# A change to a kernel

A Trainium2 kernel in raw Bass. Each change is traced through the code before it is run; then its result is given, and at the end why.

## The inputs

From the reference program:

~~~python
kernel_name = 'mk_decoder_preln_d2_seqx_r4_004f61'
~~~

The reference program's inputs, by name, type and shape:

~~~text
x: float32 [32, 100, 256]
ctx_768: float32 [32, 361, 192]
mask_BxS2_bk0: bool [32, 361]
mask_1x1xSxS2_bk0: bool [1, 1, 100, 361]
L0_attn_w_qkv: float32 [256, 768]
L0_attn_w_proj: float32 [256, 256]
L0_xattn_ln_x_g: float32 [192]
L0_xattn_ln_x_b: float32 [192]
L0_xattn_ln_l_g: float32 [256]
L0_xattn_ln_l_b: float32 [256]
L0_xattn_qn_g: float32 [64]
L0_xattn_kn_g: float32 [64]
L0_xattn_Wq: float32 [256, 256]
L0_xattn_Wkv: float32 [512, 192]
L0_xattn_Wlkv: float32 [512, 256]
L0_xattn_Wo: float32 [256, 256]
L0_xattn_bo: float32 [256]
L0_ffn_in_proj_w: float32 [768, 256]
L0_ffn_in_proj_b: float32 [768]
L0_ffn_out_proj_w: float32 [256, 256]
L0_ffn_out_proj_b: float32 [256]
L0_ffn_gate_w: float32 [8, 256]
L0_ffn_gate_b: float32 [8]
L0_ffn_expert_w: float32 [8, 256, 256]
L0_ffn_expert_b: float32 [8, 256]
L0_ffn_ln1_w: float32 [256]
L0_ffn_ln1_b: float32 [256]
L0_ffn_ln2_w: float32 [256]
L0_ffn_ln2_b: float32 [256]
L1_attn_wq: float32 [256, 256]
L1_attn_bq: float32 [256]
L1_attn_wk: float32 [256, 256]
L1_attn_bk: float32 [256]
L1_attn_wv: float32 [256, 256]
L1_attn_bv: float32 [256]
L1_attn_wo: float32 [256, 256]
L1_attn_bo: float32 [256]
L1_attn_w1: float32 [16, 256]
L1_attn_b1: float32 [256]
L1_attn_w2: float32 [256, 16]
L1_attn_b2: float32 [16]
L1_attn_hadamard: float32 [8, 8]
L1_attn_rot: float32 [16, 8, 3]
L1_xattn_ln_gamma: float32 [256]
L1_xattn_ln_beta: float32 [256]
L1_xattn_Wq: float32 [256, 1024]
L1_xattn_Wkv: float32 [192, 2048]
L1_xattn_Wo: float32 [1024, 256]
L1_xattn_bo: float32 [256]
L1_ffn_shared_w1: float32 [1024, 256]
L1_ffn_shared_w2: float32 [256, 1024]
L1_ffn_experts_w1: float32 [8, 1024, 256]
L1_ffn_experts_w2: float32 [8, 256, 1024]
L1_ffn_gate_w: float32 [8, 256]
~~~

## The kernel

This version passes the check below. Parts that the changes do not touch are left out, as marked.

~~~python
from contextlib import ExitStack
import numpy as np
import concourse.bass as bass
from concourse import mybir
ALU = mybir.AluOpType
ACT = mybir.ActivationFunctionType
AX = mybir.AxisListType
F32 = mybir.dt.float32
BF16 = mybir.dt.bfloat16
U8 = mybir.dt.uint8
I32 = mybir.dt.int32
B, S, D = 32, 100, 256
P = 128
DC = D // P
CTX, CD = 361, 192
NH, HD = 16, 16
ROWS = 32
RG = P // ROWS
XH, XD = 4, 64
WH, WD = 16, 64
WI = WH * WD
WM = WI // P
NE = 8
HID = 4 * D
HM = HID // P
LANES = 2
PAIRS = B // LANES
BANK = 512
BANKS = 8 // LANES
MASKED = -1e30
CTX_TILES = [(0, P), (P, P), (2 * P, CTX - 2 * P)]
NT = len(CTX_TILES)
CTX_CHUNKS = [(0, P), (P, CD - P)]
QT = NH // RG
# ... lines 35 to 37 left out
def head_at(r, e, c):
    return 2 * RG * c + 2 * r + e
def semaphores(nc, ctx, phase, names):
    return Fields(**{n: ctx.enter_context(nc.semaphore(f"{phase}_{n}")) for n in names.split()})
def buffers(nc, ctx, phase, **shapes):
    return Fields(**{n: ctx.enter_context(nc.sbuf_tensor(f"{phase}_{n}", s, F32)) for n, s in shapes.items()})
def lanes_of(eng, pair):
    return [(lane, eng.snap(pair * LANES + lane), eng.snap(pair * LANES + lane + 1)) for lane in range(LANES)]
# ... lines 46 to 49 left out
def norm_stats(nc, dve, m, lanes, rows):
    for lane, b, n in lanes:
        nc.vector.bn_stats(m.stats[:, lane, :], rows(lane, b)).then_inc(m.done.stats, 1)
    dve.wait_ge(m.done.stats, lanes[-1][2])
    nc.vector.memset(m.hold[:, :], 0.0)
    for lane, b, n in lanes:
        nc.vector.bn_aggr(m.meanvar[:, lane, :], m.stats[:, lane, :]).then_inc(m.done.meanvar, 1)
# ... lines 57 to 64 left out
def turn(nc, g, out, rows, chunks):
    for c in range(chunks):
        last = nc.tensor.transpose(out[:, c * S:(c + 1) * S], rows[:, c * P:(c + 1) * P], g.ident[0:S, 0:S])
    return last
# ... lines 69 to 76 left out
        m1 = norm_of(nc, ctx, name + "_ln")
# ... lines 78 to 86 left out
        bank = lambda lane, k: g.psum[:, lane * BANKS + k, :]
        banks = lambda lane, a, b: g.psum[:, lane * BANKS + a:lane * BANKS + b, :]
# ... lines 89 to 366 left out
    for lane, b, n in lanes:
# ... lines 368 to 372 left out
    for lane, b, n in lanes:
        dve.wait_ge(z.cmp, n)
        nc.vector.tensor_tensor(u.equal[:, lane, :, :], u.equal[:, lane, :, :], g.before[:, :, :], ALU.mult).then_inc(z.ties, 1)
    for lane, b, n in lanes:
        dve.wait_ge(z.ties, n)
        nc.vector.tensor_tensor(u.above[:, lane, :, :], u.above[:, lane, :, :], u.equal[:, lane, :, :], ALU.add).then_inc(z.behind, 1)
    for lane, b, n in lanes:
        dve.wait_ge(z.behind, n)
        nc.vector.reduce_sum(u.rank[:, lane, :], u.above[:, lane, :, :], AX.X).then_inc(z.rank, 1)
def normed_cross_phase(nc, g, w, ctx_in):
    KT = NT + 1
    KEYS = NT * P + S
    PAD = (CTX, NT * P)
    width = [P] * NT + [S]
    with ExitStack() as ctx:
# ... lines 388 to 400 left out
        t.heads, t.headsT = t.y, t.qT
        bias = ctx.enter_context(nc.sbuf_tensor("cross_bias", [B, KEYS], BF16))
        pick = ctx.enter_context(nc.sbuf_tensor("cross_pick", [B, LANES, S], BF16))
        m1, m2 = norm_of(nc, ctx, "cross_ln"), norm_of(nc, ctx, "cross_ln_l")
        bank = lambda lane, k: g.psum[:, lane * BANKS + k, :]
        banks = lambda lane, a, b: g.psum[:, lane * BANKS + a:lane * BANKS + b, :]
# ... lines 407 to 555 left out
        def _(dve):
# ... lines 557 to 562 left out
            with dve.Fori(0, PAIRS) as pair:
# ... lines 564 to 629 left out
                for lane, b, n in lanes:
                    dve.wait_ge(s.rowsum, n)
                    o = bank(lane, 0)[0:S, 0:XH * (XD + 1)].rearrange("s (h d) -> s h d", d=XD + 1)
                    nc.vector.tensor_tensor(t.heads[:, lane, :].rearrange("s (h d) -> s h d", d=XD), o[:, :, 0:XD],
                                            t.rowsum[:, lane, :].unsqueeze(2).broadcast_to([S, XH, XD]), ALU.mult).then_inc(s.heads, 1)
                for lane, b, n in lanes:
                    dve.wait_ge(s.proj_ready, n)
                    nc.vector.tensor_tensor(g.x[:, b, :], g.x[:, b, :], bank(lane, 2)[0:S, 0:D], ALU.add)
TWO_PI_HI = float(np.float32(6.28125))
# ... lines 639 to 664 stand in the diff
            nc.gpsimd.memset(t.sin[:, :, :], 0.0).then_inc(s.filled, 1)
            with pool.Fori(0, PAIRS) as pair:
                for lane, b, n in lanes_of(pool, pair):
                    norm_root(nc, pool, g, m1, lane, n)
# ... lines 669 to 741 stand in the diff
            act.wait_ge(s.angle, 1)
            nc.scalar.activation(t.sin[:, 0:NQ // 2, :], t.angle[:, :, :], ACT.Sin).then_inc(s.sine, 1)
# ... lines 744 to 770 stand in the diff
            nc.vector.tensor_scalar(t.turns[:, :, :], w.rot[:, :, :], 0.25 / np.pi, None, ALU.mult).then_inc(s.turns, 1)
            dve.wait_ge(s.turns, 1)
            nc.vector.tensor_copy(whole[:, :, :], t.turns[:, :, :]).then_inc(s.whole_i, 1)
            dve.wait_ge(s.whole_i, 1)
            nc.vector.tensor_copy(t.turns[:, :, :], whole[:, :, :]).then_inc(s.whole, 1)
            nc.vector.tensor_scalar(t.near[:, :, :], w.rot[:, :, :], 0.5, None, ALU.mult).then_inc(s.whole, 1)
            dve.wait_ge(s.whole, 2)
            nc.vector.scalar_tensor_tensor(t.near[:, :, :], t.turns[:, :, :], -TWO_PI_HI, t.near[:, :, :], ALU.mult, ALU.add).then_inc(s.near, 1)
            dve.wait_ge(s.near, 1)
            nc.vector.scalar_tensor_tensor(t.near[:, :, :], t.turns[:, :, :], -TWO_PI_LO, t.near[:, :, :], ALU.mult, ALU.add).then_inc(s.near, 1)
            dve.wait_ge(s.near, 2)
            nc.vector.tensor_scalar(t.angle[:, :, :], t.near[:, :, :], PI_BELOW, -PI_BELOW, ALU.min, ALU.max).then_inc(s.angle, 1)
            dve.wait_ge(s.angle, 1)
            nc.vector.scalar_tensor_tensor(t.size[:, :, :], t.angle[:, :, :], -1.0, t.angle[:, :, :], ALU.mult, ALU.max).then_inc(s.size, 1)
            dve.wait_ge(s.size, 1)
            nc.vector.tensor_scalar(t.size[:, :, :], t.size[:, :, :], -1.0, float(np.pi / 2), ALU.mult, ALU.add).then_inc(s.size, 1)
            for e in range(2):
# ... lines 788 to 862 stand in the diff
KM = WM
MADE = [("k", 0), ("k", 1), ("k", 2), ("k", 3), ("y", 0), ("k", 4), ("k", 5), ("k", 6), ("k", 7), ("q", 0), ("q", 1)] + [
    ("v", 2 * j + half) for j in range(len(WIDE_TILES)) for half in range(2)]
# ... lines 866 to 868 left out
def wide_cross_phase(nc, g, w, ctxT_in):
    TMAX = WIDE_TILES[0][1]
    with ExitStack() as ctx:
# ... lines 872 to 879 left out
        bias = ctx.enter_context(nc.sbuf_tensor("wide_bias", [S, CTX], BF16))
        m1 = norm_of(nc, ctx, "wide_ln")
        scores = lambda i: g.psum[0:S, i % 2 * ITEM:(i % 2 + 1) * ITEM, 0:CTX]
        turned, out_bank, make_bank = lambda j: g.psum[:, 4 + j, :], g.psum[:, 6, :], g.psum[:, 7, :]
# ... lines 884 to 894 left out
        FIRST = (0, 0, 1, 1)
# ... lines 896 to 913 left out
        def _(pe):
# ... lines 915 to 918 left out
            def make(batch, u):
                lane, b, n, pairs = batch
# ... lines 921 to 943 left out
            def score(batch, i):
                lane, b, n, pairs = batch
# ... lines 946 to 950 left out
                for j in range(ITEM):
                    h = i * ITEM + j
                    rows = slice(WD * (h % 2), WD * (h % 2 + 1))
                    last = nc.tensor.matmul(scores(i)[:, j, :], t.qT[rows, lane, h // 2, :], t.kT[rows, lane, h // 2, :], start=False, stop=True)
                last.then_inc(a[i].scores_ready, 1)
            def heads_out(batch, i):
                lane, b, n, pairs = batch
# ... lines 958 to 1016 left out
        def keep(eng, copy, scaled, batch, u):
            lane, b, n, pairs = batch
            kind, i = MADE[u]
            eng.wait_ge(made[u], n)
            if kind == "y":
                for c in range(DC):
                    last = nc.scalar.activation(t.yT[:, lane, c, :], make_bank[:, c * S:(c + 1) * S], ACT.Identity,
                                                bias=w.ln[:, DC + c:DC + c + 1], scale=w.ln[:, c:c + 1])
# ... lines 1025 to 1028 left out
            else:
                kw, heads = WIDE_TILES[i // 2][1], slice(i % 2 * WH // 2, (i % 2 + 1) * WH // 2)
# ... lines 1031 to 1033 left out
        def _(act):
# ... lines 1035 to 1044 left out
            def run(batch, after):
                lane, b, n, pairs = batch
                for i in range(ITEMS):
                    end = i == ITEMS - 1
                    if not end:
                        weigh(batch, i + 1)
                    elif after:
                        weigh(after, 0)
                    if 2 * i < BETWEEN:
                        keep_by_act(after, 2 * i)
                    elif end:
                        keep_by_act(after, BETWEEN)
                    act.wait_ge(a[i].turned_ready, n)
                    nc.scalar.copy(t.probsT[:, i % 2, 0, :], turned(0)[0:TMAX, 0:NT * S]).then_inc(a[i].probsT_act, 1)
                    if 2 * i < BETWEEN:
                        keep_by_act(after, 2 * i + 1)
                    elif end:
                        keep_by_act(after, BETWEEN + 1)
                keep_by_act(after, BETWEEN + 2)
                act.wait_ge(s.headsT_ready, n)
                nc.scalar.copy(t.headsT[:, lane, 0:4, :], four(turned(0))).then_inc(s.headsT_act, 1)
                keep_by_act(after, BETWEEN + 3)
                keep_by_act(after, BETWEEN + 4)
# ... lines 1068 to 1072 left out
        def _(dve):
# ... lines 1074 to 1086 left out
            def stats(batch):
                norm_stats(nc, dve, m1, [batch[0:3]], lambda lane, b: g.x[:, b, :])
            def apply(batch):
                lane, b, n, pairs = batch
                norm_apply(nc, dve, m1, lane, n, t.y[:, lane, :], g.x[:, b, :], s.y)
# ... lines 1092 to 1094 left out
            def divide(batch, i):
                lane, b, n, pairs = batch
# ... lines 1097 to 1101 left out
            def run(batch, after):
                lane, b, n, pairs = batch
                if after:
                    stats(after)
                for i in range(ITEMS):
                    end = i == ITEMS - 1
                    if not end:
# ... lines 1109 to 1115 stand in the diff
                    elif end:
                        keep_by_dve(after, BETWEEN)
                    dve.wait_ge(a[i].turned_ready, n)
                    nc.vector.tensor_copy(t.probsT[:, i % 2, 1, :], turned(1)[0:TMAX, 0:NT * S]).then_inc(a[i].probsT_dve, 1)
                    if i > 0:
                        divide(batch, i - 1)
                    if 2 * i < BETWEEN:
                        keep_by_dve(after, 2 * i + 1)
                    elif end:
                        keep_by_dve(after, BETWEEN + 1)
                divide(batch, ITEMS - 1)
                keep_by_dve(after, BETWEEN + 2)
                dve.wait_ge(s.headsT_ready, n)
                nc.vector.tensor_copy(t.headsT[:, lane, 4:8, :], four(turned(1))).then_inc(s.headsT_dve, 1)
                keep_by_dve(after, BETWEEN + 3)
                dve.wait_ge(s.proj_ready, n)
                nc.vector.scalar_tensor_tensor(g.x[:, b, :], out_bank[0:S, 0:D], t.any[:, :], g.x[:, b, :], ALU.mult, ALU.add).then_inc(s.added, 1)
                keep_by_dve(after, BETWEEN + 4)
# ... lines 1134 to 1142 left out
UT = UNIT * S
UNITS = B // UNIT
def gate_phase(nc, g, w, f):
    with ExitStack() as ctx:
# ... lines 1147 to 1150 left out
        m1 = norm_of(nc, ctx, "gate_ln")
        bank = lambda lane, k: g.psum[:, lane * BANKS + k, :]
# ... lines 1153 to 1222 left out
def experts_phase(nc, g, w, f, w1_in, w2_in):
    with ExitStack() as ctx:
# ... lines 1225 to 1229 left out
        out_ready, scaled, added = (s.out_ready0, s.out_ready1), (s.scaled0, s.scaled1), (s.added0, s.added1)
# ... lines 1231 to 1282 left out
        def _(pool):
            with pool.Fori(0, EXPERTS // RING) as turn_:
                for k in range(RING):
                    with pool.Fori(0, UPAIRS) as pair:
                        for lane, unit, n in units(pool, turn_, k, pair):
                            for c in range(DC):
                                pool.wait_ge(scaled[c], pool.snap(n + 1))
                                part = f.sum[:, c, bass.ds(unit * UT, UT)]
# ... lines 1291 to 1313 left out
        bank = lambda lane, k: g.psum[:, lane * BANKS + k, :]
# ... lines 1315 to 1350 left out
def decoder(nc, i, out):
    with ExitStack() as ctx:
# ... lines 1353 to 1355 left out
                            before=sb("before", [S, NE, NE]), eps=sb("eps", [P, 1]), neg_half=sb("neg_half", [P, 32]))
        g.psum = ctx.enter_context(nc.psum_tensor("banks", [P, 8, BANK], F32))
# ... lines 1358 to 1368 left out
        with ExitStack() as late, ExitStack() as early:
# ... lines 1370 to 1380 left out
            cross_w = Fields(**{n: weight(early, "cross", "cross_" + n, shape) for n, shape in dict(
                q=[P, DC, D], kv0=[P, 2 * D], kv1=[CD - P, 2 * D], lkv=[P, DC, 2 * D], proj=[P, DC, D], proj_b=[1, D], ln_l=[P, 2 * DC],
                ln_x0=[P, 2], ln_x1=[CD - P, 2], qn_g=[P, 1], kn_g=[P, 1]).items()}, mask=weight(early, "cross", "cross_mask", [B, CTX], U8))
            mix_w = Fields(**{n: weight(early, "mix", "mix_" + n, shape) for n, shape in dict(
# ... lines 1385 to 1392 stand in the diff
            normed_cross_phase(nc, g, cross_w, i["ctx"])
            clear_semaphores(nc)
            causal_phase(nc, g, mix_w, True)
# ... lines 1396 to 1413 left out
def constants():
    f = np.float32
    short = lambda v: (v.astype(f).view(np.uint32) >> 16).astype(np.uint16)
    i = np.arange(S)
    inv = (1.0 / f(10000.0) ** (np.arange(0, HD, 2, dtype=f) / f(HD))).astype(f)
    ang = (i.astype(f)[:, None] * inv[None, :]).astype(f)
# ... lines 1420 to 1431 stand in the diff
    a = {n: np.asarray(v) for n, v in inputs.items()}
    rows = lambda m: np.ascontiguousarray(m.reshape(m.shape[0] // P, P, m.shape[1]).transpose(1, 0, 2))
    cols = lambda v: np.ascontiguousarray(v.reshape(-1, P).T)
    wide = lambda v: np.ascontiguousarray(np.broadcast_to(v, (S, v.shape[-1])))
    arrays = dict(constants(), x=a["x"],
# ... lines 1437 to 1441 left out
        ctx=a["ctx_768"], cross_mask=a["mask_BxS2_bk0"],
        cross_q=rows(a["L0_xattn_Wq"].T), cross_kv0=np.ascontiguousarray(a["L0_xattn_Wkv"].T[0:P]), cross_kv1=np.ascontiguousarray(a["L0_xattn_Wkv"].T[P:CD]),
        cross_lkv=rows(a["L0_xattn_Wlkv"].T), cross_proj=rows(a["L0_xattn_Wo"].T), cross_proj_b=a["L0_xattn_bo"].reshape(1, D),
        cross_ln_l=np.concatenate([cols(a["L0_xattn_ln_l_g"]), cols(a["L0_xattn_ln_l_b"])], 1),
        cross_ln_x0=np.stack([a["L0_xattn_ln_x_g"][0:P], a["L0_xattn_ln_x_b"][0:P]], 1), cross_ln_x1=np.stack([a["L0_xattn_ln_x_g"][P:], a["L0_xattn_ln_x_b"][P:]], 1),
        cross_qn_g=np.tile(a["L0_xattn_qn_g"], P // XD).reshape(P, 1), cross_kn_g=np.tile(a["L0_xattn_kn_g"], P // XD).reshape(P, 1),
# ... lines 1448 to 1456 stand in the diff
        wide_proj_b=a["L1_xattn_bo"].reshape(1, D), wide_ln=np.concatenate([cols(a["L1_xattn_ln_gamma"]), cols(a["L1_xattn_ln_beta"])], 1),
        moe_gate=rows(a["L1_ffn_gate_w"].T),
        moe_w1=np.stack([rows(m.T) for m in [a["L1_ffn_shared_w1"], *a["L1_ffn_experts_w1"]]]),
# ... lines 1460 to 1466 left out
~~~

## The check

Each version is built for the chip and then run in the instruction-level simulator with its race detector on. The run must end, and the outputs must be finite and agree with the reference within bounds. A version can fail by a data race, a semaphore race, a deadlock, NaN or inf, wrong values, a read of memory that it has not written, or a refusal by the build. The simulator fills memory that was never written with NaN and refuses most reads of bytes that still belong to an earlier tile. The race detector takes semaphore waits and drains, with what follows from them, as order. Queue order serves between TensorE's matmuls and transposes, except in the row-tile case below; on another engine it does not order a compute instruction's write after an earlier compute instruction's read, whatever the distance. It also counts as data races, when nothing orders them, two engines on one PSUM bank and 32-partition quadrant, reads included; two matmuls from different row tiles of one tiling mode into one bank and quadrant; and two Pool instructions in which different Q7 cores both read or both write the same 16 partitions, the cores being counted from each operand's start partition. A wait on an engine's compute instruction covers its earlier compute instructions. Most reads of SBUF or PSUM bytes last written under another tensor's name are refused, padding included.

## Change 1, to the kernel above

~~~diff
--- before.py
+++ after.py
@@ -639,26 +639,48 @@
 TWO_PI_LO = float(2 * np.pi - 6.28125)
 PI_BELOW = float(np.nextafter(np.float32(np.pi), np.float32(0)))
 NQ = 8
+ROTATED = NH // RG
+SETS = 2
+GROUPS = [(lane, part) for part in (1, 0) for lane in range(LANES)]
+VROWS = 32
 def rotation_phase(nc, g, w):
-    ROUNDS = 8
+    STEPS = len(GROUPS) * RG
     with ExitStack() as ctx:
-        s = semaphores(nc, ctx, "rot", "filled folded_ready folded turns whole_i whole near angle size cosine sine k_bias y yT_ready yT qkv_ready q kv "
-                       "vectors_ready vectors turned mixed_im mixed squares norms kT_ready kmax kmin spread_in spread_ready ends inverse ratios ratio mean_ready heads "
-                       "headsT_ready headsT proj_ready")
-        h_ready = [ctx.enter_context(nc.semaphore(f"rot_tanh_in_ready{k}")) for k in range(ROUNDS)]
-        h_done = [ctx.enter_context(nc.semaphore(f"rot_tanh{k}")) for k in range(ROUNDS)]
-        VW = 2 * NQ
-        t = buffers(nc, ctx, "rot", y=[S, LANES, D], yT=[P, LANES, DC, S], q=[P, LANES, 2, 2 * DC * S], v=[S, LANES, D],
-                    h=[P, LANES, 2, DC, 2, QT * S], w2=[P, DC, VW], b2=[S, VW], k_bias=[P, 2, DC], cos=[S, PAIRS, NH], sin=[S, PAIRS, NH],
-                    turns=[S, 4, NH], near=[S, 4, NH], angle=[S, 4, NH], size=[S, 4, NH],
-                    vec=[S, LANES, 2, NH, VW], by_cos=[S, LANES, 2, NH, NQ], by_sin=[S, LANES, 2, NH, NQ], mixed=[S, LANES, 2, NH, NQ],
-                    norms=[S, LANES, 2, NH], ends=[NH, LANES, 2], spread=[NH, LANES, 2, NH], span=[S, LANES, 2, NH],
-                    ratios=[S, LANES, 2, NH], inverse=[S, LANES, 2, NH], ratio=[S, LANES, NH], heads=[S, LANES, D], headsT=[P, LANES, DC, S])
-        whole = ctx.enter_context(nc.sbuf_tensor("rot_whole", [S, 4, NH], I32))
+        s = semaphores(nc, ctx, "rot", "filled folded_ready folded turns whole_i whole near angle size cosine sine k_bias y yT_ready yT mean_ready mean "
+                       "k_norms_ready k_norms kT_ready kmin spread_in spread_ready ends q_norms_ready span inverse ratios ratio heads headsT_ready headsT "
+                       "proj_ready added")
+        each = lambda name, count: [ctx.enter_context(nc.semaphore(f"rot_{name}{k}")) for k in range(count)]
+        qk_ready, q_kept, k_kept, v_ready, v_kept = (each(n, LANES) for n in ("qk_ready", "q_kept", "k_kept", "v_ready", "v_kept"))
+        h_ready, h_done = each("tanh_in_ready", STEPS), each("tanh", STEPS)
+        vectors_ready, turned, mixed_ready, squares = (each(n, len(GROUPS)) for n in ("vectors_ready", "turned", "mixed_ready", "squares"))
+        t = buffers(nc, ctx, "rot", y=[S, LANES, D], yT=[P, LANES, DC, S], q=[P, SETS, LANES, 2, QT * S], v=[S, LANES, D],
+                    h=[P, 2, DC, QT * S], w2=[P, DC, VROWS], b2=[P, 1], k_bias=[P, 2, DC], cos=[P, PAIRS, ROTATED], sin=[P, PAIRS, ROTATED],
+                    turns=[P, 4, ROTATED], near=[P, 4, ROTATED], angle=[P, 4, ROTATED], size=[P, 4, ROTATED],
+                    by_cos=[P, LANES, 2, QT * S], by_sin=[P, LANES, 2, QT * S], squares=[VROWS, LANES, 2, QT * S],
+                    k_norms=[S, LANES, NH], k_ends=[NH, 2 * LANES], spread=[NH, 2 * LANES, NH], ends=[S, 2, LANES * NH], span=[S, 2, LANES * NH],
+                    inverse=[S, 2, LANES * NH], ratios=[S, 2, LANES * NH], ratio=[S, LANES, NH], mean=[S, LANES, D], heads=[S, LANES, D],
+                    headsT=[P, LANES, DC, S])
+        whole = ctx.enter_context(nc.sbuf_tensor("rot_whole", [P, 4, ROTATED], I32))
         m1 = norm_of(nc, ctx, "rot_ln")
-        bank = lambda lane, k: g.psum[:, lane * BANKS + k, :]
-        banks = lambda lane, a, b: g.psum[:, lane * BANKS + a:lane * BANKS + b, :]
+        tanh_in = lambda k, m: g.psum[:, k % 2 * DC + m, 0:QT * S]
+        vec = lambda group: g.psum[:, 4 + group % 2, :]
+        make, side = g.psum[:, 6, :], g.psum[:, 7, :]
+        by_lane = lambda ps: ps[0:S, :].rearrange("s (l d) -> s l d", l=LANES)
+        by_chunk = lambda ps: ps[:, 0:LANES * DC * S].rearrange("p (l c s) -> p l c s", l=LANES, c=DC)
         block = ctx.enter_context(nc.Block())
+        def pair_of(eng, pair):
+            fixed = isinstance(pair, int)
+            at = (lambda e: e) if fixed else eng.snap
+            return pair, at(pair + 1), [(lane, at(pair * LANES + lane), at(pair * LANES + lane + 1)) for lane in range(LANES)]
+        def pairs(eng, run):
+            with eng.Fori(0, PAIRS // SETS - 1) as two:
+                some = [(k % SETS, *pair_of(eng, eng.snap(two * SETS + k))) for k in range(SETS + 1)]
+                for k in range(SETS):
+                    run(some[k], some[k + 1])
+            ends = [(k % SETS, *pair_of(eng, PAIRS - SETS + k)) for k in range(SETS)]
+            run(ends[0], ends[1])
+            run(ends[1], None)
+        FIRST = (0, *pair_of(None, 0))
         @block.gpsimd
         def _(pool):
             nc.gpsimd.memset(t.cos[:, :, :], 1.0).then_inc(s.filled, 1)
@@ -669,73 +691,131 @@
         @block.tensor
         def _(pe):
             pe.wait_ge(g.loaded.rot, g.total.rot)
-            for part in range(2):
+            for c in range(DC):
+                nc.tensor.matmul(make[:, c * VROWS:(c + 1) * VROWS], w.w2T[:, c * P:(c + 1) * P], w.hadamard[:, 0:VROWS], start=True, stop=True)
+            nc.tensor.matmul(side[:, 0:1], w.hadamard[:, :], w.b2[:, :], start=True, stop=True).then_inc(s.folded_ready, 1)
+            pe.wait_ge(s.folded, 1)
+            def make_rows(pr):
+                pe.wait_ge(s.y, pr[3][-1][2])
+                for lane in range(LANES):
+                    last = turn(nc, g, make[:, lane * DC * S:], t.y[:, lane, :], DC)
+                last.then_inc(s.yT_ready, 1)
+            def make_qk(pr, lane):
+                if lane == 0:
+                    pe.wait_ge(s.yT, pr[2])
+                else:
+                    pe.wait_ge(q_kept[lane - 1], pr[2])
+                    pe.wait_ge(k_kept[lane - 1], pr[2])
+                for m in range(2 * DC):
+                    for c in range(DC):
+                        last = nc.tensor.matmul(make[:, m * S:(m + 1) * S], w.qkv[:, c, m * P:(m + 1) * P], t.yT[:, lane, c, :], start=(c == 0), stop=(c == DC - 1))
+                last.then_inc(qk_ready[lane], 1)
+            def make_v(pr, lane):
+                if lane == 0:
+                    pe.wait_ge(q_kept[LANES - 1], pr[2])
+                    pe.wait_ge(k_kept[LANES - 1], pr[2])
+                else:
+                    pe.wait_ge(v_kept[lane - 1], pr[2])
                 for c in range(DC):
-                    at = c * VW + part * NQ
-                    nc.tensor.matmul(bank(0, 0)[:, at:at + NQ], w.w2T[:, part, c * P:(c + 1) * P], w.hadamard[:, :], start=True, stop=True)
-                last = nc.tensor.matmul(bank(0, 1)[0:S, part * NQ:(part + 1) * NQ], w.b2[:, part, :], w.hadamard[:, :], start=True, stop=True)
-            last.then_inc(s.folded_ready, 1)
-            pe.wait_ge(s.folded, 1)
-            with pe.Fori(0, PAIRS) as pair:
-                lanes = lanes_of(pe, pair)
-                for lane, b, n in lanes:
-                    pe.wait_ge(s.y, n)
-                    turn(nc, g, bank(lane, 0), t.y[:, lane, :], DC).then_inc(s.yT_ready, 1)
-                for lane, b, n in lanes:
-                    pe.wait_ge(s.yT, n)
-                    for m in range(2 * DC):
-                        for c in range(DC):
-                            nc.tensor.matmul(bank(lane, 1 if m < DC else 3)[:, m % DC * S:(m % DC + 1) * S], w.qkv[:, c, m * P:(m + 1) * P],
-                                             t.yT[:, lane, c, :], start=(c == 0), stop=(c == DC - 1))
+                    nc.tensor.matmul(make[0:S, 0:D], t.yT[:, lane, c, :], w.qkv[:, c, 2 * D:3 * D], start=(c == 0), stop=False)
+                nc.tensor.matmul(make[0:S, 0:D], g.ones[0:1, 0:S], w.v_b[:, :], start=False, stop=True).then_inc(v_ready[lane], 1)
+            def mean(pr):
+                pe.wait_ge(v_kept[LANES - 1], pr[2])
+                last = nc.tensor.matmul(make[0:S, :], w.uniform[:, :], t.v[:, :, :].rearrange("s l d -> s (l d)"), start=True, stop=True)
+                last.then_inc(s.mean_ready, 1)
+            def first_layer(pr, k):
+                group, r = k // RG, k % RG
+                lane, part = GROUPS[group]
+                if r == 0:
+                    pe.wait_ge((k_kept if part else q_kept)[lane], pr[2])
+                rows = slice(ROWS * r, ROWS * (r + 1))
+                for m in range(DC):
+                    last = nc.tensor.matmul(tanh_in(k, m), w.w1[rows, m * P:(m + 1) * P], t.q[rows, pr[0], lane, part, :], start=True, stop=True)
+                last.then_inc(h_ready[k], 1)
+            def last_layer(pr, k):
+                group, r = k // RG, k % RG
+                if r == 0 and group >= 2:
+                    pe.wait_ge(turned[group - 2], pr[2])
+                pe.wait_ge(h_done[k], pr[2])
+                for m in range(DC):
+                    last = nc.tensor.matmul(vec(group)[VROWS * r:VROWS * (r + 1), 0:QT * S], t.w2[:, m, :], t.h[:, k % 2, m, :], start=(m == 0), stop=(m == DC - 1))
+                if r == RG - 1:
+                    last.then_inc(vectors_ready[group], 1)
+            def mix(pr, group, bank):
+                lane, part = GROUPS[group]
+                if lane == 0:
+                    pe.wait_ge(turned[group], pr[2])
+                    pe.wait_ge(turned[group + 1], pr[2])
+                nc.tensor.matmul(bank[0:VROWS, 0:QT * S], w.real[:, :], t.by_cos[:, lane, part, :], start=True, stop=False)
+                nc.tensor.matmul(bank[0:VROWS, 0:QT * S], w.imag[:, :], t.by_sin[:, 1 - lane, part, :], start=False, stop=True).then_inc(mixed_ready[group], 1)
+            def norms(pr, part, ready):
+                for lane in range(LANES):
+                    pe.wait_ge(squares[GROUPS.index((lane, part))], pr[2])
+                    for j in range(ROTATED):
+                        at = (lane * ROTATED + j) * RG
+                        last = nc.tensor.matmul(side[0:S, at:at + RG], t.squares[:, lane, part, j * S:(j + 1) * S], w.sum8[:, :], start=True, stop=True)
+                last.then_inc(ready, 1)
+            def run(pr, after):
+                n = pr[2]
+                for k in range(STEPS):
+                    if k < STEPS - 1:
+                        first_layer(pr, k + 1)
+                    elif after:
+                        first_layer(after, 0)
+                    if k == 0:
+                        mean(pr)
+                    elif k == 2 and after:
+                        pe.wait_ge(s.mean, n)
+                        make_rows(after)
+                    elif k == 4 and after:
+                        make_qk(after, 0)
+                    elif k == 11:
+                        norms(pr, 1, s.k_norms_ready)
+                    elif k == 12:
+                        pe.wait_ge(s.k_norms, n)
+                        for lane in range(LANES):
+                            last = nc.tensor.transpose(side[0:NH, lane * S:(lane + 1) * S], t.k_norms[:, lane, :], g.ident[0:S, 0:S])
+                        last.then_inc(s.kT_ready, 1)
+                    last_layer(pr, k)
+                    if k == 8:
+                        mix(pr, 0, side)
+                    elif k == 9:
+                        pe.wait_ge(squares[0], n)
+                        mix(pr, 1, side)
+                    elif k == 13:
+                        pe.wait_ge(s.spread_in, n)
+                        nc.tensor.matmul(side[0:S, 0:2 * LANES * NH], g.ones[0:NH, 0:S], t.spread[:, :, :].rearrange("h a b -> h (a b)"),
+                                         start=True, stop=True).then_inc(s.spread_ready, 1)
+                if after:
+                    make_qk(after, 1)
+                mix(pr, 2, vec(2))
+                mix(pr, 3, vec(3))
+                if after:
+                    make_v(after, 0)
+                pe.wait_ge(s.ends, n)
+                norms(pr, 0, s.q_norms_ready)
+                if after:
+                    make_v(after, 1)
+                pe.wait_ge(s.heads, n)
+                for lane in range(LANES):
+                    last = turn(nc, g, vec(0)[:, lane * DC * S:], t.heads[:, lane, :], DC)
+                last.then_inc(s.headsT_ready, 1)
+                pe.wait_ge(s.headsT, n)
+                for lane in range(LANES):
+                    rows = by_lane(vec(1))[:, lane, :]
                     for c in range(DC):
-                        nc.tensor.matmul(bank(lane, 2)[0:S, 0:D], t.yT[:, lane, c, :], w.qkv[:, c, 2 * D:3 * D], start=(c == 0), stop=False)
-                    nc.tensor.matmul(bank(lane, 2)[0:S, 0:D], g.ones[0:1, 0:S], w.v_b[:, :], start=False, stop=True).then_inc(s.qkv_ready, 1)
-                def last_layer(lane, n, k):
-                    part, half = k // 4, k // 2 % 2
-                    pe.wait_ge(h_done[k], n)
-                    for j in range(2):
-                        for e in range(2):
-                            for c in range(DC):
-                                at, o = (e * DC + c) * S, (part * NH + head_at(2 * half + j, e, c)) * VW
-                                for m in range(DC):
-                                    last = nc.tensor.matmul(bank(lane, 3)[0:S, o:o + VW], t.h[:, lane, k // 2 % 2, m, j, at:at + S], t.w2[:, m, :],
-                                                            start=(m == 0), stop=(m == DC - 1))
-                    return last
-                for k in range(ROUNDS):
-                    part, half, m = k // 4, k // 2 % 2, k % 2
-                    for lane, b, n in lanes:
-                        if k == 0:
-                            pe.wait_ge(s.q, n)
-                            pe.wait_ge(s.kv, n)
-                        else:
-                            pe.wait_ge(h_done[k - 1], n)
-                        for j in range(2):
-                            r = 2 * half + j
-                            rows = slice(ROWS * r, ROWS * (r + 1))
-                            last = nc.tensor.matmul(bank(lane, j)[:, 0:QT * S], w.w1[rows, m * P:(m + 1) * P], t.q[rows, lane, part, :], start=True, stop=True)
-                        last.then_inc(h_ready[k], 1)
-                    if k % 2 == 0 and k:
-                        for lane, b, n in lanes:
-                            last_layer(lane, n, k - 1)
-                for lane, b, n in lanes:
-                    last_layer(lane, n, ROUNDS - 1).then_inc(s.vectors_ready, 1)
-                for lane, b, n in lanes:
-                    nc.tensor.matmul(bank(lane, 2)[0:S, 0:D], w.uniform[:, :], t.v[:, lane, :], start=True, stop=True).then_inc(s.mean_ready, 1)
-                for lane, b, n in lanes:
-                    pe.wait_ge(s.norms, n)
-                    nc.tensor.transpose(bank(lane, 0)[0:NH, 0:S], t.norms[:, lane, 1, :], g.ident[0:S, 0:S]).then_inc(s.kT_ready, 1)
-                for lane, b, n in lanes:
-                    pe.wait_ge(s.spread_in, n)
-                    nc.tensor.matmul(bank(lane, 1)[0:S, 0:2 * NH], g.ones[0:NH, 0:S], t.spread[:, lane, :, :].rearrange("h a b -> h (a b)"),
-                                     start=True, stop=True).then_inc(s.spread_ready, 1)
-                for lane, b, n in lanes:
-                    pe.wait_ge(s.heads, n)
-                    turn(nc, g, bank(lane, 1), t.heads[:, lane, :], DC).then_inc(s.headsT_ready, 1)
-                for lane, b, n in lanes:
-                    pe.wait_ge(s.headsT, n)
-                    for c in range(DC):
-                        nc.tensor.matmul(bank(lane, 2)[0:S, 0:D], t.headsT[:, lane, c, :], w.proj[:, c, :], start=(c == 0), stop=False)
-                    nc.tensor.matmul(bank(lane, 2)[0:S, 0:D], g.ones[0:1, 0:S], w.proj_b[:, :], start=False, stop=True).then_inc(s.proj_ready, 1)
+                        nc.tensor.matmul(rows, t.headsT[:, lane, c, :], w.proj[:, c, :], start=(c == 0), stop=False)
+                    last = nc.tensor.matmul(rows, g.ones[0:1, 0:S], w.proj_b[:, :], start=False, stop=True)
+                last.then_inc(s.proj_ready, 1)
+                if after:
+                    pe.wait_ge(s.added, n)
+            make_rows(FIRST)
+            for lane in range(LANES):
+                make_qk(FIRST, lane)
+            for lane in range(LANES):
+                make_v(FIRST, lane)
+            first_layer(FIRST, 0)
+            pairs(pe, run)
         @block.scalar
         def _(act):
             act.wait_ge(s.filled, 2)
@@ -744,27 +824,63 @@
             act.wait_ge(s.size, 2)
             nc.scalar.activation(t.cos[:, 0:NQ // 2, :], t.size[:, :, :], ACT.Sin).then_inc(s.cosine, 1)
             act.wait_ge(s.k_bias, 1)
-            with act.Fori(0, PAIRS) as pair:
-                lanes = lanes_of(act, pair)
-                for lane, b, n in lanes:
-                    act.wait_ge(s.yT_ready, n)
-                    nc.scalar.copy(t.yT[:, lane, :, :], bank(lane, 0)[:, 0:DC * S].rearrange("p (c s) -> p c s", s=S)).then_inc(s.yT, 1)
-                for lane, b, n in lanes:
-                    act.wait_ge(s.qkv_ready, n)
-                    for e in range(2):
-                        for c in range(DC):
-                            at = (e * DC + c) * S
-                            nc.scalar.activation(t.q[:, lane, 1, at:at + S], bank(lane, 3)[:, c * S:(c + 1) * S], ACT.Identity,
-                                                 bias=t.k_bias[:, e, c:c + 1], scale=w.half[:, e:e + 1])
-                    nc.scalar.copy(t.v[:, lane, :], bank(lane, 2)[0:S, 0:D]).then_inc(s.kv, 1)
-                for k in range(ROUNDS):
-                    for lane, b, n in lanes:
-                        act.wait_ge(h_ready[k], n)
-                        nc.scalar.activation(t.h[:, lane, k // 2 % 2, k % 2, :, :], banks(lane, 0, 2)[:, :, 0:QT * S], ACT.Tanh,
-                                             bias=w.b1[:, k % 2:k % 2 + 1]).then_inc(h_done[k], 1)
-                for lane, b, n in lanes:
-                    act.wait_ge(s.headsT_ready, n)
-                    nc.scalar.copy(t.headsT[:, lane, :, :], bank(lane, 1)[:, 0:DC * S].rearrange("p (c s) -> p c s", s=S)).then_inc(s.headsT, 1)
+            def keep_rows(pr):
+                act.wait_ge(s.yT_ready, pr[2])
+                nc.scalar.copy(t.yT[:, :, :, :], by_chunk(make)).then_inc(s.yT, 1)
+            def keep_k(pr, lane):
+                act.wait_ge(qk_ready[lane], pr[2])
+                for e in range(2):
+                    for c in range(DC):
+                        at = (e * DC + c) * S
+                        last = nc.scalar.activation(t.q[:, pr[0], lane, 1, at:at + S], make[:, (DC + c) * S:(DC + c + 1) * S], ACT.Identity,
+                                                    bias=t.k_bias[:, e, c:c + 1], scale=w.half[:, e:e + 1])
+                last.then_inc(k_kept[lane], 1)
+            def keep_v(pr, lane):
+                act.wait_ge(v_ready[lane], pr[2])
+                nc.scalar.copy(t.v[:, lane, :], make[0:S, 0:D]).then_inc(v_kept[lane], 1)
+            def tanh(pr, k):
+                act.wait_ge(h_ready[k], pr[2])
+                for m in range(DC):
+                    last = nc.scalar.activation(t.h[:, k % 2, m, :], tanh_in(k, m), ACT.Tanh, bias=w.b1[:, m:m + 1])
+                last.then_inc(h_done[k], 1)
+            def square(pr, group, bank):
+                lane, part = GROUPS[group]
+                act.wait_ge(mixed_ready[group], pr[2])
+                nc.scalar.activation(t.squares[:, lane, part, :], bank[0:VROWS, 0:QT * S], ACT.Square).then_inc(squares[group], 1)
+            def run(pr, after):
+                n = pr[2]
+                for k in range(STEPS):
+                    if k < STEPS - 1:
+                        tanh(pr, k + 1)
+                    elif after:
+                        tanh(after, 0)
+                    if k == 0:
+                        act.wait_ge(s.mean_ready, n)
+                        nc.scalar.copy(t.mean[:, :, :], by_lane(make)).then_inc(s.mean, 1)
+                    elif k == 2 and after:
+                        keep_rows(after)
+                    elif k == 4 and after:
+                        keep_k(after, 0)
+                    elif k == 8:
+                        square(pr, 0, side)
+                    elif k == 9:
+                        square(pr, 1, side)
+                if after:
+                    keep_k(after, 1)
+                square(pr, 2, vec(2))
+                square(pr, 3, vec(3))
+                if after:
+                    keep_v(after, 0)
+                    keep_v(after, 1)
+                act.wait_ge(s.headsT_ready, n)
+                nc.scalar.copy(t.headsT[:, :, :, :], by_chunk(vec(0))).then_inc(s.headsT, 1)
+            keep_rows(FIRST)
+            for lane in range(LANES):
+                keep_k(FIRST, lane)
+            for lane in range(LANES):
+                keep_v(FIRST, lane)
+            tanh(FIRST, 0)
+            pairs(act, run)
         @block.vector
         def _(dve):
             dve.wait_ge(g.loaded.rot, g.total.rot)
@@ -788,75 +904,83 @@
                 last = nc.vector.tensor_scalar(t.k_bias[:, e, :], w.qk_b[:, DC:2 * DC], w.half[:, e:e + 1], None, ALU.mult)
             last.then_inc(s.k_bias, 1)
             dve.wait_ge(s.folded_ready, 1)
-            nc.vector.tensor_copy(t.w2[:, :, :], bank(0, 0)[:, 0:DC * VW].rearrange("p (c v) -> p c v", v=VW))
-            nc.vector.tensor_copy(t.b2[:, :], bank(0, 1)[0:S, 0:VW]).then_inc(s.folded, 1)
+            nc.vector.tensor_copy(t.w2[:, :, :], make[:, 0:DC * VROWS].rearrange("p (c v) -> p c v", v=VROWS))
+            nc.vector.tensor_copy(t.b2[:, :], side[:, 0:1]).then_inc(s.folded, 1)
             dve.wait_ge(s.folded, 1)
             dve.wait_ge(s.sine, 1)
             dve.wait_ge(s.cosine, 1)
-            with dve.Fori(0, PAIRS) as pair:
-                lanes = lanes_of(dve, pair)
-                both = lanes[-1][2]
-                norm_stats(nc, dve, m1, lanes, lambda lane, b: g.x[:, b, :])
-                for lane, b, n in lanes:
+            def stats(pr):
+                norm_stats(nc, dve, m1, pr[3], lambda lane, b: g.x[:, b, :])
+            def apply(pr):
+                for lane, b, n in pr[3]:
                     norm_apply(nc, dve, m1, lane, n, t.y[:, lane, :], g.x[:, b, :], s.y)
-                for lane, b, n in lanes:
-                    dve.wait_ge(s.qkv_ready, n)
-                    for e in range(2):
-                        for c in range(DC):
-                            at = (e * DC + c) * S
-                            last = nc.vector.tensor_scalar(t.q[:, lane, 0, at:at + S], bank(lane, 1)[:, c * S:(c + 1) * S], w.qk_b[:, c:c + 1],
-                                                           w.half[:, e:e + 1], ALU.add, ALU.mult)
-                    last.then_inc(s.q, 1)
-                for lane, b, n in lanes:
-                    dve.wait_ge(s.vectors_ready, n)
-                    nc.vector.tensor_tensor(t.vec[:, lane, :, :, :].rearrange("s a h v -> s (a h) v"), bank(lane, 3)[0:S, :].rearrange("s (i v) -> s i v", v=VW),
-                                            t.b2[:, :].unsqueeze(1).broadcast_to([S, 2 * NH, VW]), ALU.add).then_inc(s.vectors, 1)
-                for lane, b, n in lanes:
-                    dve.wait_ge(s.vectors, both)
-                    for part in range(2):
-                        turn_by = lambda table: table[:, pair, :].unsqueeze(2).broadcast_to([S, NH, NQ])
-                        nc.vector.tensor_tensor(t.by_cos[:, lane, part, :, :], t.vec[:, lane, part, :, 0:NQ], turn_by(t.cos), ALU.mult)
-                        last = nc.vector.tensor_tensor(t.by_sin[:, lane, part, :, :], t.vec[:, 1 - lane, part, :, NQ:VW], turn_by(t.sin), ALU.mult)
-                    last.then_inc(s.turned, 1)
-                for lane, b, n in lanes:
-                    dve.wait_ge(s.turned, n)
-                    nc.vector.tensor_tensor(t.mixed[:, lane, :, :, :], t.by_cos[:, lane, :, :, :], t.by_sin[:, lane, :, :, :], ALU.add).then_inc(s.mixed, 1)
-                for lane, b, n in lanes:
-                    dve.wait_ge(s.mixed, n)
-                    nc.vector.tensor_tensor(t.by_cos[:, lane, :, :, :], t.mixed[:, lane, :, :, :], t.mixed[:, lane, :, :, :], ALU.mult).then_inc(s.squares, 1)
-                for lane, b, n in lanes:
-                    dve.wait_ge(s.squares, n)
-                    nc.vector.reduce_sum(t.norms[:, lane, :, :], t.by_cos[:, lane, :, :, :], AX.X).then_inc(s.norms, 1)
-                for lane, b, n in lanes:
-                    dve.wait_ge(s.kT_ready, n)
-                    nc.vector.reduce_max(t.ends[:, lane, 0:1], bank(lane, 0)[0:NH, 0:S], AX.X)
-                    nc.vector.tensor_reduce(t.ends[:, lane, 1:2], bank(lane, 0)[0:NH, 0:S], AX.X, ALU.min).then_inc(s.kmin, 1)
-                for lane, b, n in lanes:
-                    dve.wait_ge(s.kmin, n)
-                    for k in range(2):
-                        last = nc.vector.tensor_scalar(t.spread[:, lane, k, :], g.ident[0:NH, 0:NH], t.ends[:, lane, k:k + 1], None, ALU.mult)
-                    last.then_inc(s.spread_in, 1)
-                for lane, b, n in lanes:
-                    dve.wait_ge(s.spread_ready, n)
-                    nc.vector.tensor_tensor(t.span[:, lane, :, :], bank(lane, 1)[0:S, 0:2 * NH].rearrange("s (k h) -> s k h", h=NH),
-                                            t.norms[:, lane, 0, :].unsqueeze(1).broadcast_to([S, 2, NH]), ALU.mult).then_inc(s.ends, 1)
-                for lane, b, n in lanes:
-                    dve.wait_ge(s.ends, n)
-                    nc.vector.reciprocal(t.inverse[:, lane, :, :], t.span[:, lane, :, :]).then_inc(s.inverse, 1)
-                for lane, b, n in lanes:
-                    dve.wait_ge(s.inverse, n)
-                    nc.vector.tensor_tensor(t.ratios[:, lane, :, :], t.span[:, lane, :, :], t.inverse[:, lane, :, :], ALU.mult).then_inc(s.ratios, 1)
-                for lane, b, n in lanes:
-                    dve.wait_ge(s.ratios, n)
-                    nc.vector.tensor_tensor(t.ratio[:, lane, :], t.ratios[:, lane, 0, :], t.ratios[:, lane, 1, :], ALU.mult).then_inc(s.ratio, 1)
-                for lane, b, n in lanes:
-                    dve.wait_ge(s.ratio, n)
-                    dve.wait_ge(s.mean_ready, n)
-                    nc.vector.tensor_tensor(t.heads[:, lane, :].rearrange("s (h d) -> s h d", d=HD), bank(lane, 2)[0:S, 0:D].rearrange("s (h d) -> s h d", d=HD),
-                                            t.ratio[:, lane, :].unsqueeze(2).broadcast_to([S, NH, HD]), ALU.mult).then_inc(s.heads, 1)
-                for lane, b, n in lanes:
-                    dve.wait_ge(s.proj_ready, n)
-                    nc.vector.tensor_tensor(g.x[:, b, :], g.x[:, b, :], bank(lane, 2)[0:S, 0:D], ALU.add)
+            def keep_q(pr, lane):
+                dve.wait_ge(qk_ready[lane], pr[2])
+                for e in range(2):
+                    for c in range(DC):
+                        at = (e * DC + c) * S
+                        last = nc.vector.tensor_scalar(t.q[:, pr[0], lane, 0, at:at + S], make[:, c * S:(c + 1) * S], w.qk_b[:, c:c + 1],
+                                                       w.half[:, e:e + 1], ALU.add, ALU.mult)
+                last.then_inc(q_kept[lane], 1)
+            def turn_by(pr, group):
+                lane, part = GROUPS[group]
+                rows = vec(group)[:, 0:QT * S].rearrange("p (j s) -> p j s", s=S)
+                dve.wait_ge(vectors_ready[group], pr[2])
+                for table, out in ((t.cos, t.by_cos), (t.sin, t.by_sin)):
+                    last = nc.vector.scalar_tensor_tensor(out[:, lane, part, :].rearrange("p (j s) -> p j s", s=S), rows, t.b2[:, :],
+                                                          table[:, pr[1], :].unsqueeze(2).broadcast_to([P, ROTATED, S]), ALU.add, ALU.mult)
+                last.then_inc(turned[group], 1)
+            def run(pr, after):
+                n = pr[2]
+                if after:
+                    stats(after)
+                    apply(after)
+                for k in range(STEPS):
+                    if k == 4 and after:
+                        keep_q(after, 0)
+                    elif k == 11:
+                        dve.wait_ge(s.k_norms_ready, n)
+                        nc.vector.tensor_copy(t.k_norms[:, :, :].rearrange("s l h -> s (l h)"), side[0:S, 0:LANES * NH]).then_inc(s.k_norms, 1)
+                    if k % RG == RG - 1:
+                        turn_by(pr, k // RG)
+                    if k == 12:
+                        dve.wait_ge(s.kT_ready, n)
+                        kT = side[0:NH, 0:LANES * S].rearrange("h (l s) -> h l s", s=S)
+                        nc.vector.reduce_max(t.k_ends[:, 0:LANES], kT, AX.X)
+                        nc.vector.tensor_reduce(t.k_ends[:, LANES:2 * LANES], kT, AX.X, ALU.min).then_inc(s.kmin, 1)
+                        dve.wait_ge(s.kmin, n)
+                        nc.vector.tensor_tensor(t.spread[:, :, :], g.ident[0:NH, 0:NH].unsqueeze(1).broadcast_to([NH, 2 * LANES, NH]),
+                                                t.k_ends[:, :].unsqueeze(2).broadcast_to([NH, 2 * LANES, NH]), ALU.mult).then_inc(s.spread_in, 1)
+                    elif k == 13:
+                        dve.wait_ge(s.spread_ready, n)
+                        nc.vector.tensor_copy(t.ends[:, :, :].rearrange("s k h -> s (k h)"), side[0:S, 0:2 * LANES * NH]).then_inc(s.ends, 1)
+                if after:
+                    keep_q(after, 1)
+                dve.wait_ge(s.q_norms_ready, n)
+                nc.vector.tensor_tensor(t.span[:, :, :], side[0:S, 0:LANES * NH].unsqueeze(1).broadcast_to([S, 2, LANES * NH]), t.ends[:, :, :],
+                                        ALU.mult).then_inc(s.span, 1)
+                dve.wait_ge(s.span, n)
+                nc.vector.reciprocal(t.inverse[:, :, :], t.span[:, :, :]).then_inc(s.inverse, 1)
+                dve.wait_ge(s.inverse, n)
+                nc.vector.tensor_tensor(t.ratios[:, :, :], t.span[:, :, :], t.inverse[:, :, :], ALU.mult).then_inc(s.ratios, 1)
+                dve.wait_ge(s.ratios, n)
+                for lane in range(LANES):
+                    least, most = (t.ratios[:, k, lane * NH:(lane + 1) * NH].rearrange("s (e c r) -> s e c r", e=2, c=DC) for k in range(2))
+                    last = nc.vector.tensor_tensor(t.ratio[:, lane, :].rearrange("s (c r e) -> s e c r", c=DC, e=2), least, most, ALU.mult)
+                last.then_inc(s.ratio, 1)
+                dve.wait_ge(s.ratio, n)
+                dve.wait_ge(s.mean, n)
+                nc.vector.tensor_tensor(t.heads[:, :, :].rearrange("s l (h d) -> s (l h) d", d=HD), t.mean[:, :, :].rearrange("s l (h d) -> s (l h) d", d=HD),
+                                        t.ratio[:, :, :].rearrange("s l h -> s (l h)").unsqueeze(2).broadcast_to([S, LANES * NH, HD]), ALU.mult).then_inc(s.heads, 1)
+                dve.wait_ge(s.proj_ready, n)
+                for lane, b, nb in pr[3]:
+                    last = nc.vector.tensor_tensor(g.x[:, b, :], g.x[:, b, :], by_lane(vec(1))[:, lane, :], ALU.add)
+                last.then_inc(s.added, 1)
+            stats(FIRST)
+            apply(FIRST)
+            for lane in range(LANES):
+                keep_q(FIRST, lane)
+            pairs(dve, run)
 WIDE_TILES = [(0, 121), (121, 120), (241, 120)]
 ITEM = 2
 ITEMS = WH // ITEM
@@ -1109,7 +1233,7 @@
                         peak(batch, i + 1)
                     elif after:
                         peak(after, 0)
-                    if i == 0 and after:
+                    if i == 1 and after:
                         apply(after)
                     if 2 * i < BETWEEN:
                         keep_by_dve(after, 2 * i)
@@ -1385,8 +1509,9 @@
                 qkv=[P, DC, 3 * D], in_b=[P, 3 * DC], proj=[P, DC, D], proj_b=[1, D], gate=[P, DC, NE], gate_b=[1, NE], expert=[P, DC, NE * D],
                 expert_b=[NE, D], ln1_w=[S, D], ln1_b=[S, D], ln2_w=[S, D], ln2_b=[S, D], cos=[S, D], sin=[S, D]).items()})
             rot_w = Fields(**{n: weight(early, "rot", "rot_" + n, shape) for n, shape in dict(
-                qkv=[P, DC, 3 * D], qk_b=[P, 2 * DC], v_b=[1, D], proj=[P, DC, D], proj_b=[1, D], w1=[P, D], b1=[P, DC], w2T=[NQ, 2, D],
-                b2=[NQ, 2, S], hadamard=[NQ, NQ], rot=[S, 4, NH], half=[P, 2], uniform=[S, S]).items()})
+                qkv=[P, DC, 3 * D], qk_b=[P, 2 * DC], v_b=[1, D], proj=[P, DC, D], proj_b=[1, D], w1=[P, D], b1=[P, DC], w2T=[2 * NQ, D],
+                b2=[2 * NQ, 1], hadamard=[2 * NQ, RG * VROWS], rot=[P, 4, ROTATED], half=[P, 2], uniform=[S, S],
+                real=[P, VROWS], imag=[P, VROWS], sum8=[VROWS, RG]).items()})
             g.loads += wide_loads
             causal_phase(nc, g, self_w, False)
             clear_semaphores(nc)
@@ -1420,12 +1545,20 @@
     cos, sin = np.cos(ang).astype(f), np.sin(ang).astype(f)
     half = (np.arange(P)[:, None] // HD % 2 == np.arange(2)[None, :]).astype(f)
     e = np.arange(NE)
+    row, of = np.arange(P)[:, None], np.arange(VROWS)[None, :]
+    part_of = lambda part: ((row // VROWS == of // NQ) & (row % VROWS == part * NQ + of % NQ)).astype(f)
     return dict(
         ident=np.eye(P, dtype=f), ident_b=short(np.eye(P, dtype=f)),
         causal=short(np.tile(np.where(i[None, :] > i[:, None], f(MASKED), f(0)), (1, QT))),
-        half_scaled=half * f(HD ** -0.5), rot_half=half, rot_uniform=np.full((S, S), 1.0 / S, f), ones=np.ones((NH, P), f),
+        half_scaled=half * f(HD ** -0.5), rot_half=half, rot_real=part_of(0), rot_imag=part_of(1),
+        rot_sum8=(np.arange(VROWS)[:, None] // NQ == np.arange(RG)[None, :]).astype(f), rot_uniform=np.full((S, S), 1.0 / S, f), ones=np.ones((NH, P), f),
         before=np.broadcast_to((e[None, :] < e[:, None]).astype(f), (S, NE, NE)).copy(),
         mix_cos=np.tile(np.repeat(cos, 2, axis=1), (1, NH)), mix_sin=np.tile(np.stack([-sin, sin], -1).reshape(S, HD), (1, NH)))
+def two_blocks(m):
+    out = np.zeros((2 * NQ, RG, VROWS), m.dtype)
+    for part in range(2):
+        out[part * NQ:(part + 1) * NQ, :, part * NQ:(part + 1) * NQ] = m[:, None, :]
+    return out.reshape(2 * NQ, RG * VROWS)
 def kernel(**inputs):
     import concourse.bacc as bacc
     from concourse.bass_utils import run_bass_kernel_spmd
@@ -1448,9 +1581,9 @@
         rot_qkv=rows(np.concatenate([a["L1_attn_wq"], a["L1_attn_wk"], a["L1_attn_wv"]], 1)),
         rot_qk_b=np.concatenate([cols(a["L1_attn_bq"]), cols(a["L1_attn_bk"])], 1), rot_v_b=a["L1_attn_bv"].reshape(1, D),
         rot_proj=rows(a["L1_attn_wo"]), rot_proj_b=a["L1_attn_bo"].reshape(1, D), rot_w1=np.tile(a["L1_attn_w1"], (P // HD, 1)),
-        rot_b1=cols(a["L1_attn_b1"]), rot_w2T=np.ascontiguousarray(a["L1_attn_w2"].T.reshape(2, NQ, D).transpose(1, 0, 2)),
-        rot_b2=np.ascontiguousarray(np.broadcast_to(a["L1_attn_b2"].reshape(2, NQ).T[:, :, None], (NQ, 2, S))), rot_hadamard=a["L1_attn_hadamard"],
-        rot_rot=np.ascontiguousarray(np.broadcast_to(a["L1_attn_rot"][:, :NQ // 2, 0].T, (S, NQ // 2, NH))),
+        rot_b1=cols(a["L1_attn_b1"]), rot_w2T=a["L1_attn_w2"].T,
+        rot_b2=a["L1_attn_b2"].reshape(2 * NQ, 1), rot_hadamard=two_blocks(a["L1_attn_hadamard"]),
+        rot_rot=np.repeat(a["L1_attn_rot"][:, :NQ // 2, 0][[[head_at(r, e, c) for e in range(2) for c in range(DC)] for r in range(RG)]].transpose(0, 2, 1), ROWS, axis=0),
         ctxT=np.ascontiguousarray(a["ctx_768"].transpose(2, 0, 1)), wide_mask=a["mask_1x1xSxS2_bk0"].reshape(S, CTX),
         wide_q=rows(a["L1_xattn_Wq"]), wide_k0=a["L1_xattn_Wkv"][0:P, 0:WI], wide_k1=a["L1_xattn_Wkv"][P:CD, 0:WI],
         wide_v0=a["L1_xattn_Wkv"][0:P, WI:], wide_v1=a["L1_xattn_Wkv"][P:CD, WI:], wide_proj=rows(a["L1_xattn_Wo"]),
~~~

### Trace

1. Hunks in order.
- `rotation_phase` setup: new semaphores, buffers re-laid as [P, …] with `q` in two SETS. New PSUM map: `tanh_in` banks 0-3, `vec` banks 4-5, `make` bank 6, `side` bank 7. Adds the helpers `pair_of` and `pairs`, and `FIRST`.
- TensorE: folding, `make_rows`, `make_qk`, `make_v`, `mean`, two layers, `mix`, `norms`, pipelined `run`.
- ScalarE: `keep_rows`, `keep_k`, `keep_v`, `tanh`, `square`.
- VectorE: `stats`, `apply`, `keep_q`, `turn_by`, and the norm-ratio chain.
- Wide phase: `apply(after)` moves from i == 0 to i == 1.
- Weight shapes: `w2T`, `b2`, `hadamard`, `rot`, `real`, `imag`, `sum8`.
- Host: selector constants, `two_blocks`, new array layouts.

2. Loop helper. PAIRS = 16, SETS = 2, so `Fori(0, 7)`. Trip 0 handles (0→1) and (1→2), trip 3 handles (6→7) and (7→8), and trip 6 handles (12→13) and (13→14). The tail runs (14→15) and (15→None). The set index `k % SETS` equals the pair's parity each time. `pr` is (set, pair, pair+1, lanes), so `pr[2]` matches semaphores raised once per pair. `s.y` rises per lane and is awaited at `pr[3][-1][2]` = 2·pair+2. The counts agree.

3. Space. Old phase buffers are about 14136 floats a partition; the new ones are about 13113, since `h` shrinks from 6400 to 1600 while `q` grows to 3200. Weights shrink too. No overflow arises.

4. Host layouts. `w2T` [16,256] against `hadamard[:, 0:32]` gives [128,32] with columns 16-31 zero. `b2` comes as [128,1] through `hadamard` as the stationary operand. `rot` is gathered to (r, pair, j) with j = e·DC+c, as `at` orders it, then repeated 32 times. `real` picks rows 32r+q and `imag` picks 32r+8+q; `by_sin[:, 1 - lane, …]` keeps the old lane swap. The values look right.

5. First layer. Does row tile r at step k meet another row tile in one bank? Step k+1 writes the banks of step k−1. `last_layer(pr, k - 1)` has already executed `pe.wait_ge(h_done[k], pr[2])` for that step, and `h_done` is raised by ScalarE's tanh, which waited on `h_ready`. So the earlier matmuls are complete. This is closed.

6. The `make` bank between TensorE and its readers. `make_rows(after)` waits `s.mean`. `make_qk` lane 0 waits `s.yT`; lane 1 waits `q_kept[0]` and `k_kept[0]`. `make_v` lane 0 waits `q_kept[1]` and `k_kept[1]`, lane 1 waits `v_kept[0]`, and `mean` waits `v_kept[1]`. TensorE never writes while a reader is open.

7. The two readers of `make` after `make_qk`. TensorE writes `make[:, m * S:(m + 1) * S]` for m = 0..3: columns 0-399 of bank 6, all 128 partitions, then one `qk_ready[lane]`. The removed code put q and k apart with `bank(lane, 1 if m < DC else 3)`; that separation is gone.

8. Is there an order between them? VectorE's `keep_q` runs `dve.wait_ge(qk_ready[lane], pr[2])` and reads `make[:, c * S:(c + 1) * S]`, columns 0-199. ScalarE's `keep_k` runs `act.wait_ge(qk_ready[lane], pr[2])` and reads `make[:, (DC + c) * S:…]`, columns 200-399. Both touch bank 6 in every quadrant. Disjoint columns do not help: the Trainium skill's PSUM page says collisions go by bank and quadrant, reads against reads included.

9. First trip. TensorE issues `make_qk(FIRST, 0)`, raising `qk_ready[0]` to 1. VectorE, past `apply(FIRST)`, is released into four `tensor_scalar` reads. ScalarE, past `keep_rows(FIRST)`, is released into four `activation` reads by the same value. VectorE does not wait `k_kept[0]` and ScalarE does not wait `q_kept[0]`; only TensorE waits for both, before lane 1. Nothing puts one read before the other.

10. Middle and last trips. With pair 7 next, VectorE calls `keep_q(after, 0)` at k = 4 and ScalarE calls `keep_k(after, 0)` after `tanh(pr, 5)`; again only `qk_ready[0]` ≥ 8 gates each. For pair 15 the same holds at value 16, and lane 1 repeats it after the steps. Could tanh 5 order them? It depends on TensorE's first layer, not on VectorE's q reads. The conflict therefore stands on every pair.

11. Remaining places. `side` passes from mix 0 to mix 1 via `squares[0]`, to norms via `squares`, to transposes via `s.k_norms`, to the spread via `s.spread_in`, and to q norms via `s.ends`. `vec` banks are reused after `turned[group - 2]`; the next pair starts after `s.added`. `t.y` is rewritten after VectorE has passed `qk_ready`, which follows the transposes. `scalar_tensor_tensor` takes one PSUM tensor with the second from SBUF, which is legal.

12. Deadlock. At the end of `run`, TensorE's `s.ends` wait is met at VectorE's k = 13, before `keep_q(after, 1)`. ScalarE squares groups 2 and 3 before the v copies, so `norms(pr, 0, …)` can proceed before `make_v(after, 1)`. No cycle appears.

13. Wide move. At i = 0 VectorE now does keep 1 before `apply`; `MADE` gives it as kind "k", while "y" is unit 4, reached at i = 2. The TensorE ordering lines there are left out, so nothing more can be claimed.

14. Forecast: the arithmetic, counts and waits around TensorE look sound, but VectorE and ScalarE read bank 6 after the same `qk_ready` with no order between them. It is met at the very first pair and on every schedule lacks an ordering edge. A data race by PSUM bank conflict is expected.

Verdict before the run: it fails with a data race (chance of passing: 4 in 100).

### Result

The version failed with a data race.

~~~text
PsumBankConflict: PSUM bank conflict (core 0): Activation READ(banks) and the earlier DVE READ(banks) both use PSUM bank 6, partitions 0-31, and nothing orders them: the earlier instruction is DVE instruction #2827 and engine Activation is only synchronized with DVE instructions through #2823.
Prior Instruction I-2672 : DVE TensorScalarPtr out=[dt.float32@rot_q_set+300:[[3200, 128], [1, 100]]] in=[dt.float32@banks_set+3172:[[4096, 128], [1, 100]], dt.float32@w_rot_qk_b_set+1:[[4, 128], [1, 1]], dt.float32@w_rot_half_set+1:[[2, 128], [1, 1]]] op0=AluOpType.add reverse0=False op1=AluOpType.mult reverse1=False apply_transpose=False is_tensor_scalar_addr=False is_scalar_tensor_tensor=False is_tensor_tensor_scan=False negate_second_output=False  update:S[rot_q_kept0]++1
Current Instruction I-2315 : ACT Activation wait:S[rot_qk_ready0]>=1 out=[dt.float32@rot_q_set+400:[[3200, 128], [1, 100]]] in=[dt.float32@banks_set+3272:[[4096, 128], [1, 100]], dt.float32@rot_k_bias_set:[[4, 128], [1, 1]], dt.float32@w_rot_half_set:[[2, 128], [1, 1]], 0] func=ActivationFunctionType.Identity 
~~~

## Trying a fix

Step 8 found it. Bank 6 starts at 3072, so DVE's 3172 is `keep_q`'s last read and Activation's 3272 is `keep_k`'s first, gated only by `rot_qk_ready0` >= 1. `keep_k` must also wait for `q_kept[lane]`, which covers every call and both lanes.

~~~diff
--- before.py
+++ after.py
@@ -830,4 +830,5 @@
             def keep_k(pr, lane):
                 act.wait_ge(qk_ready[lane], pr[2])
+                act.wait_ge(q_kept[lane], pr[2])
                 for e in range(2):
                     for c in range(DC):
~~~

`q_kept[lane]` rises once per pair on VectorE's last q read, so `pr[2]` is the right count. The new risk is a deadlock, but VectorE reaches both `keep_q` calls needing only tanh steps and squares that ScalarE issues before the matching `keep_k`. Its next increment follows `k_kept` through TensorE. Other bank hand-overs look ordered; wrong values later or the partly hidden wide-phase move remain possible. Chance of passing: 86 in 100.

The patched version failed with a data race.

~~~text
PsumBankConflict: PSUM bank conflict (core 0): Activation READ(banks) and the earlier PE WRITE(banks) both use PSUM bank 7, partitions 0-31, and nothing orders them: the earlier instruction is PE instruction #7361 and engine Activation is only synchronized with PE instructions through #7352. Two engines may not access one 2048-byte PSUM bank within the same 32-partition quadrant at the same time, reads included and whether or not their bytes overlap (here partitions 0-99 on PE and 0-31 on Activation): the bank is one single-ported RAM per partition and the hardware does not arbitrate. On trn2 the NEFF runs to completion and NRT reports TRAINIUM_NC_ERROR_TYPE_PSUM_COLLISION (NRT_EXEC_COMPLETED_WITH_ERR, code 1004), a colliding read can return corrupted data and a colliding Activation or DVE write is mostly dropped; measured for every pairing of a PE write, an Activation read or write and a DVE read or write in one block, clean across quadrants and across banks. Order the two with a semaphore wait, or put them on different banks. (neuron-cc's scheduler fences such pairs, in a pass conc
~~~

### A second try, on top of the first

The first fault is gone: the q/k conflict on bank 6 is not reported, and one that it hid shows on bank 7, `side`. The Activation read of partitions 0-31 is `square(pr, 1, side)`. The PE write of partitions 0-99 is `norms(pr, 1, s.k_norms_ready)`, whose lane 0 waits only for `squares[0]`, already met before mix 1, and then writes `side[0:S, ...]`. TensorE's last wait on ScalarE before that is `h_done[10]`, and ScalarE issues square 1 after tanh 10, so that read may still be open. `squares[1]` is awaited only before lane 1's matmuls. Step 11 passed this hand-over. The change's per-lane wait inside `norms` set it off; both waits have to precede the first write. The message is cut after "conc", past the needed facts.

~~~diff
--- before.py
+++ after.py
@@ -752,4 +752,5 @@
                 for lane in range(LANES):
                     pe.wait_ge(squares[GROUPS.index((lane, part))], pr[2])
+                for lane in range(LANES):
                     for j in range(ROTATED):
                         at = (lane * ROTATED + j) * RG
~~~

Both squares of a part are now complete before `norms` touches bank 7, so square 1 cannot meet the write. Counts are unchanged. No deadlock should arise: square 1 needs only tanh 10 and mix 1, and squares 2 and 3 precede ScalarE's v copies. The same waits already existed, only later. What remains is a fault still hidden in later pairs, the numerical result, or the wide-phase move, whose TensorE lines are partly left out. Chance of passing: 86 in 100.

The patched version passed the check.

The pass, in simulation and not on a chip, confirms both waits together; the `norms` wait was not run alone. Both races are cured, giving up the overlap of q and k reads. Part 0's squares read banks 4 and 5, so its earlier lane 1 wait is not needed. Try 1's "needing only tanh steps and squares" is false: `keep_rows` and, for lane 1, `keep_k` of lane 0 are needed too.

## Why change 1 failed

The deciding rule, on the Trainium skill's PSUM page, is that two engines may not use one bank and 32-partition quadrant unordered, reads included. TensorE's waits on `q_kept` and `k_kept` guard its own next write, not one reader against the other. The old kernel kept the reads apart with `bank(lane, 1 if m < DC else 3)`.

The second race falls under the same rule, between a write and an open read. Before TensorE writes a bank and quadrant again, what it has waited for has to cover every earlier read of them by another engine. `squares[0]` covers only the first square of `side`, although the second square reads the same bank. The removed code had no such reader: it squared `t.mixed` in SBUF, on VectorE.

A chip would be harmed where the accesses overlap: the page measured ScalarE-read with VectorE-read, and TensorE-write with ScalarE-read, raising `PSUM_COLLISION`, even at disjoint columns, and says that colliding readers mostly get wrong data.

The trace in hindsight. Steps 7 to 9 decided it: one bank, one semaphore, two reading engines, and no edge between them. The first result confirms this at the first pair, lane 0.

Step 11 is false in "to norms via `squares`". Lane 0's matmuls in `norms(pr, 1, …)` waited for `squares[0]` alone, while `square(pr, 1, side)` could still be reading bank 7. `h_done[10]` is raised before that square, and `h_done[11]` is awaited only after those matmuls. Step 14's "waits around TensorE look sound" fails with it. The run of the first try reported this second race, and the patched version passed once both lanes' squares were awaited first.

Step 13 rightly left the wide move open, since the TensorE lines there are not printed; the patched version keeps that move and passed.

To carry over. When a change moves two outputs into one PSUM bank and 32-partition quadrant, check that their readers on different engines are ordered against each other, not only against the writer; and when a bank and quadrant are written again, check that the waits before the first write cover, directly or by what follows from them, every earlier reader on another engine.
